# A change to a kernel

A Trainium2 kernel in raw Bass. Each change is traced through the code before it is run; then its result is given, and at the end why.

## The inputs

From the reference program:

~~~python
kernel_name = 'mk_gnn_resnorm_d4_gnn_r64_9af2a5'
~~~

The reference program's inputs, by name, type and shape:

~~~text
x: float32 [10000, 512]
src: int32 [2500]
dst: int32 [2500]
edge_attr_20: float32 [2500, 20]
edge_attr_4: float32 [2500, 4]
edge_attr_64: float32 [2500, 64]
edge_weight: float32 [2500]
L0_gnn_W1: float32 [1088, 512]
L0_gnn_b1: float32 [512]
L0_gnn_W2: float32 [512, 512]
L0_gnn_b2: float32 [512]
L0_gnn_W3: float32 [1024, 512]
L0_gnn_b3: float32 [512]
L0_gnn_W4: float32 [512, 512]
L0_gnn_b4: float32 [512]
L0_gnn_gamma: float32 [512]
L0_gnn_beta: float32 [512]
L1_gnn_W_l: float32 [512, 512]
L1_gnn_b_l: float32 [512]
L1_gnn_W_r: float32 [512, 512]
L1_gnn_gamma: float32 [512]
L1_gnn_beta: float32 [512]
L2_gnn_w_in2f_s: float32 [128, 32]
L2_gnn_w_in2f_v: float32 [128, 32]
L2_gnn_W1: float32 [20, 32]
L2_gnn_b1: float32 [32]
L2_gnn_W2: float32 [32, 192]
L2_gnn_b2: float32 [192]
L2_gnn_w_f2o1_s: float32 [64, 128]
L2_gnn_w_f2o1_v: float32 [64, 128]
L2_gnn_w_f2o2_s: float32 [128, 128]
L2_gnn_w_f2o2_v: float32 [128, 128]
L3_gnn_W: float32 [512, 1536]
~~~

## The kernel

This version passes the check below. Parts that the changes do not touch are left out, as marked.

~~~python
from contextlib import ExitStack, contextmanager
import numpy as np
import concourse.bass as bass
from concourse import mybir
F32 = mybir.dt.float32
I32 = mybir.dt.int32
ALU = mybir.AluOpType
ACT = mybir.ActivationFunctionType
AX_X = mybir.AxisListType.X
P = 128
N = 10000
D = 512
KB = D // P
E = 2500
EDGE_TILES = -(-E // P)
LAST_START = E - P
OVERLAP = (EDGE_TILES - 1) * P - LAST_START
ROWS = 10240
NODE_TILES = ROWS // P
LAST_VALID_TILE = N // P
GROUP = 4
GROUPS = EDGE_TILES // GROUP
EDGE64, EDGE20 = 64, 20
F = 32
B = 128
HEADS = 8
# ... lines 27 to 33 stand in the diff
    pass
def at_rows(index_column):
    return bass.IndirectOffsetOnAxis(ap=index_column, axis=0)
def message_phase(nc, k):
    with phase(nc, "m_") as (sb, ps, sem), ExitStack() as ctx:
        w1 = sb("w1", [P, 2 * KB, D])
        w1a = sb("w1a", [EDGE64, D])
        w2 = sb("w2", [P, KB, D])
        w3b = sb("w3b", [P, KB, D])
        bias = sb("bias", [P, 2, KB])
        attrT = [sb(f"attrT{i}", [EDGE64, D]) for i in range(2)]
        x_in = sb("x_in", [P, 2, 2, D])
        xT = sb("xT", [P, 2, 2, KB, D])
        hidT = [sb("hid1T", [P, 2, KB, D]), sb("hid2T", [P, 2, KB, D])]
# ... lines 48 to 69 left out
        y4, cut = sb("y4", [P, EDGE_TILES, 4]), sb("cut", [P, EDGE_TILES])
# ... lines 71 to 94 left out
        STEPS = CHUNKS // GROUPS
# ... lines 96 to 127 left out
        def _(pool):
# ... lines 129 to 144 left out
            def finish_chunk(c, layer, g, q):
# ... lines 146 to 150 left out
                nc.gpsimd.tensor_tensor(hid_buf(layer, g)[:, q, :], rec[:, c % 2, :], h[:, c % 2, :],
                                        ALU.add).then_inc(hid_done, 1)
            def scatter(n):
# ... lines 154 to 159 left out
                pool.indirect_dma_start(
                    k.sum0[:, :], at_rows(k.unique[:, 1, n:n + 1]),
                    tile_sum[:, n % 2, :], None, compute_op=ALU.add).then_inc(scattered, 16)
# ... lines 163 to 331 left out
        def _(dve):
# ... lines 333 to 346 left out
            def compare(s, same):
# ... lines 348 to 361 left out
                step(nc.vector.tensor_tensor(unique_f[:, s, :], unique_f[:, s, :], col_f[:, s, :], ALU.add))
# ... lines 363 to 366 left out
            def count(n):
                t, part = n // PARTS, n % PARTS
                step(nc.vector.tensor_scalar(counted[:, :], row_i[:, part * (E // PARTS):(part + 1) * (E // PARTS)],
                                             col_f[:, 1, t:t + 1], None, ALU.is_equal, ALU.add,
                                             accum_out=degree[:, part, t:t + 1]))
            def filter_positive(g):
# ... lines 373 to 375 left out
                nc.vector.tensor_scalar(hT[0:F, :], p_F[0:F, :], b1e[:, 0:1], 0.0, ALU.add, ALU.max
                                        ).then_inc(pos_done, 1)
            def filter_softplus(g):
                dve.wait_ge(pos_done, g + 1)
                dve.wait_ge(act_h, 3 * g + 3)
                nc.vector.scalar_tensor_tensor(out=hT[0:F, :], in0=mag[:, :], scalar=-LOG2,
                                               in1=hT[0:F, :], op0=ALU.add, op1=ALU.add).then_inc(h20_done, 1)
# ... lines 383 to 412 left out
            for layer, g, q in slots:
                if g < GROUPS:
# ... lines 415 to 418 left out
                    nc.vector.tensor_scalar(h[:, c % 2, :], p_H[c % 3][:, :], bias[:, layer, q:q + 1], None,
                                            ALU.add).then_inc(h_done, 1)
# ... lines 421 to 433 left out
                    if c % STEPS >= 6:
                        first = GROUP * (c // STEPS) + 2 * (c % STEPS - 6)
                        filter_tile(first)
                        filter_tile(first + 1)
            for part in range(1, PARTS):
                step(nc.vector.tensor_tensor(degree[:, 0, :], degree[:, 0, :], degree[:, part, :], ALU.add))
# ... lines 440 to 447 left out
        def sem(name):
            sems.append(nc.alloc_semaphore(prefix + name))
            return sems[-1]
# ... lines 451 to 454 left out
def row_scale(pool, k, var, mean, tmp, rstd, shift, done, base, norms=1):
    factor, add = (1.0, LN_EPS) if norms == 1 else (1.0 + LN_EPS + LN_EPS ** 2, LN_EPS ** 3)
    nc = k.nc
    pool.sem_inc(k.passed_pool, 1)
    nc.gpsimd.tensor_scalar(tmp, var, factor, add, ALU.mult, ALU.add).then_inc(done, 1)
# ... lines 460 to 464 left out
def dense_phase(nc, k):
    with phase(nc, "d_") as (sb, ps, sem), ExitStack() as ctx:
# ... lines 467 to 469 left out
        xb, y, yn, yg, xbeta, zz, x1, x1T, p_row, p_sq = (
            two("xb"), two("y"), two("yn"), two("yg"), two("xbeta"), two("zz"), two("x1"),
            two("x1T", (P, KB, P)), two("p"), two("psq"))
        stats, mv, small = two("stats", (P, 2, 6)), two("mv", (P, 2, 2)), two("small", (P, 2, 4))
# ... lines 474 to 484 left out
        st2_done, mv2_done, sc2_done, x1_done, x1_turned, x1T_done, p_done, row_done, sq_done, acc_done = (
            sem(n) for n in ("st2", "mv2", "sc2", "x1", "x1_turned", "x1T", "pp", "row", "sq", "acc"))
# ... lines 487 to 507 left out
        def _(sp):
# ... lines 509 to 522 left out
            def store_x1(i, b):
                sp.wait_ge(x1_done, i + 1)
                sp.dma_start(rows(k.x1, i), x1[b][:, :]).then_inc(x1_out[b], 16)
# ... lines 526 to 538 left out
        def _(pe):
# ... lines 540 to 544 left out
            def transposes(out, row, done):
                for c in range(KB):
                    last = nc.tensor.transpose(out[:, c * P:(c + 1) * P], row[:, c * P:(c + 1) * P], k.ident[:, :])
                last.then_inc(done, 1)
            def first(i):
                return isinstance(i, int) and i < 2
            def turn_x1(i, b):
# ... lines 552 to 554 left out
                transposes(p_xT, x1[b], x1_turned)
            def hidden(i, b):
                pe.wait_ge(xT_in[b], landed(i, b))
                if not first(i):
# ... lines 559 to 565 left out
            def root(i, b):
# ... lines 567 to 569 left out
                if not first(i):
# ... lines 571 to 573 left out
            def output(i, b):
# ... lines 575 to 577 left out
                if not first(i):
# ... lines 579 to 582 left out
        def _(act):
            first = lambda i: isinstance(i, int) and i < 2
            for out, row in ((b4_row, k.L0_b4), (gamma_row, k.L0_gamma), (beta_row, k.L0_beta)):
                act.dma_start(out[:, :], row.rearrange("(a n) -> a n", a=1).to_broadcast([P, D])).then_inc(rows_in, 16)
            act.dma_start(w4[:, :, :], k.L0_W4.rearrange("(c p) n -> p c n", p=P)).then_inc(w4_in, 16)
            act.dma_start(wr[:, :, :], k.L1_Wr.rearrange("(c p) n -> p c n", p=P)).then_inc(wr_in, 16)
            def x1_turned_out(i, b):
                act.wait_ge(x1_turned, i + 1)
                if not first(i):
# ... lines 592 to 594 left out
            def normalise_y(i, b):
                act.wait_ge(sc_done, 3 * i + 3)
                if not first(i):
                    act.wait_ge(yg_done, i - 1)
                nc.scalar.activation(yn[b][:, :], y[b][:, :], ACT.Identity, bias=small[b][:, 0, 2:3],
                                     scale=small[b][:, 0, 1:2]).then_inc(yn_done, 1)
            def u_turned_out(i, b):
                act.wait_ge(u_turned, i + 1)
                if not first(i):
# ... lines 604 to 606 left out
            def denominator(i, b):
                act.wait_ge(h_done, i + 1)
                if not first(i):
# ... lines 610 to 615 left out
            def normalise_x1(i, b):
                act.wait_ge(sc2_done, 3 * i + 3)
                if not first(i):
                    act.wait_ge(x1_turned, i - 1)
                    act.wait_ge(x1_out[b], landed(i - 2, b))
                nc.scalar.activation(x1[b][:, :], zz[b][:, :], ACT.Identity, bias=small[b][:, 1, 2:3],
                                     scale=small[b][:, 1, 1:2]).then_inc(x1_done, 1)
            def root_out(i, b):
                act.wait_ge(p_done, i + 1)
                if not first(i):
# ... lines 626 to 632 left out
        def _(dve):
            first = lambda i: isinstance(i, int) and i < 2
            def residual(i, b):
                dve.wait_ge(o_done, i + 1)
                dve.wait_ge(xb_done, i + 1)
                if not first(i):
                    dve.wait_ge(yn_done, i - 1)
                nc.vector.tensor_tensor(y[b][:, :], p_o[b][:, :], xb[b][:, :], ALU.add).then_inc(y_done, 1)
                dve.wait_ge(y_done, i + 1)
                nc.vector.bn_stats(stats[b][:, 0, :], y[b][:, :]).then_inc(st_done, 1)
                dve.wait_ge(st_done, i + 1)
                if not first(i):
                    dve.wait_ge(sc_done, 3 * i - 3)
                dve.sem_inc(k.passed_dve, 1)
                nc.vector.bn_aggr(mv[b][:, 0, :], stats[b][:, 0, :]).then_inc(mv_done, 1)
            def accumulate(i, b):
# ... lines 649 to 655 left out
                for s, part in enumerate((p_row, p_sq)):
                    if valid:
                        nc.vector.tensor_tensor(k.column_acc[0:valid, s, :], k.column_acc[0:valid, s, :],
                                                part[b][0:valid, :], ALU.add).then_inc(acc_done, 1)
            def hidden(i, b):
                dve.wait_ge(h_pre, i + 1)
                dve.wait_ge(z_in[b], landed(i, b))
                if not first(i):
                    dve.wait_ge(step_done, i - 1)
                    dve.wait_ge(u_done, i - 1)
                nc.vector.tensor_tensor(h[b][:, :], p_h[b][:, :], z[b][:, :], ALU.add).then_inc(h_done, 1)
            def second_norm(i, b):
                dve.wait_ge(yg_done, i + 1)
                dve.wait_ge(xbeta_done, i + 1)
                if not first(i):
                    dve.wait_ge(x1_done, i - 1)
                nc.vector.tensor_tensor(zz[b][:, :], yg[b][:, :], xbeta[b][:, :], ALU.add).then_inc(zz_done, 1)
                dve.wait_ge(zz_done, i + 1)
                nc.vector.bn_stats(stats[b][:, 1, :], zz[b][:, :]).then_inc(st2_done, 1)
                dve.wait_ge(st2_done, i + 1)
                if not first(i):
                    dve.wait_ge(sc2_done, 3 * i - 3)
                dve.sem_inc(k.passed_dve, 1)
                nc.vector.bn_aggr(mv[b][:, 1, :], stats[b][:, 1, :]).then_inc(mv2_done, 1)
            def divide(i, b):
                dve.wait_ge(den_done, 2 * i + 2)
                if not first(i):
# ... lines 683 to 691 left out
        def _(pool):
            first = lambda i: isinstance(i, int) and i < 2
# ... lines 694 to 696 left out
            def finish_u(i, b):
                pool.wait_ge(step_done, i + 1)
                if not first(i):
                    pool.wait_ge(u_turned, i - 1)
                nc.gpsimd.tensor_tensor(u[b][:, :], rec[b][:, :], h[b][:, :], ALU.add).then_inc(u_done, 1)
            def add_beta(i, b):
                pool.wait_ge(x_in[b], landed(i, b))
                if not first(i):
                    pool.wait_ge(zz_done, i - 1)
                nc.gpsimd.tensor_tensor(xbeta[b][:, :], x[b][:, :], beta_row[:, :], ALU.add).then_inc(xbeta_done, 1)
            def scale_y(i, b):
                pool.wait_ge(mv_done, i + 1)
                if not first(i):
                    pool.wait_ge(yn_done, i - 1)
                row_scale(pool, k, mv[b][:, 0, 1:2], mv[b][:, 0, 0:1], small[b][:, 0, 0:1], small[b][:, 0, 1:2],
                          small[b][:, 0, 2:3], sc_done, 3 * i)
            def add_b4(i, b):
                pool.wait_ge(x_in[b], landed(i, b))
                if not first(i):
                    pool.wait_ge(y_done, i - 1)
                nc.gpsimd.tensor_tensor(xb[b][:, :], x[b][:, :], b4_row[:, :], ALU.add).then_inc(xb_done, 1)
            def times_gamma(i, b):
                pool.wait_ge(yn_done, i + 1)
                if not first(i):
                    pool.wait_ge(zz_done, i - 1)
                nc.gpsimd.tensor_tensor(yg[b][:, :], yn[b][:, :], gamma_row[:, :], ALU.mult).then_inc(yg_done, 1)
            def scale_x1(i, b):
                pool.wait_ge(mv2_done, i + 1)
                if not first(i):
                    pool.wait_ge(x1_done, i - 1)
                row_scale(pool, k, mv[b][:, 1, 1:2], mv[b][:, 1, 0:1], small[b][:, 1, 0:1], small[b][:, 1, 1:2],
                          small[b][:, 1, 2:3], sc2_done, 3 * i)
            run(pool, [(1, finish_u), (2, scale_y), (2, add_beta), (2, times_gamma), (1, add_b4), (2, scale_x1)])
def aggregate_phase(nc, k):
    with phase(nc, "a_") as (sb, ps, sem), ExitStack() as ctx:
# ... lines 732 to 752 left out
        def _(pool):
            for t in range(EDGE_TILES):
                if t >= 4:
                    pool.wait_ge(x_in[t % 4], 16 * (t // 4))
                pool.indirect_dma_start(k.src_rows_sb[:, t, :], None, k.x1[:, :], at_rows(k.index[:, 0, t:t + 1])
# ... lines 758 to 761 left out
            for t in range(EDGE_TILES):
# ... lines 763 to 765 left out
                pool.indirect_dma_start(k.p[:, :], at_rows(k.unique[:, 1, t:t + 1]), tile_sum[:, t, :], None,
                                        compute_op=ALU.add).then_inc(scattered, 16)
# ... lines 768 to 840 left out
        def _(dve):
            count = [0]
            def correct(part, rows, factor):
                if count[0] >= 2:
                    dve.wait_ge(corrected, count[0] - 1)
                nc.vector.scalar_tensor_tensor(out=k.column_acc[:, part, :], in0=rows, scalar=factor,
                                               in1=k.column_acc[:, part, :], op0=ALU.mult, op1=ALU.add
# ... lines 848 to 872 left out
                                                op0=ALU.mult, op1=ALU.subtract))
            step(nc.vector.tensor_scalar(var[:, :], var[:, :], 0.0, LN_EPS, ALU.max, ALU.add))
            ident = k.ident[:, :].rearrange("p (a f) -> p a f", a=1).to_broadcast([P, KB, P])
            tmp3 = tmp[:, :].rearrange("p (c f) -> p c f", c=KB)
            step(nc.vector.tensor_tensor(tmp3, var[:, :].rearrange("p (c f) -> p c f", c=KB), ident, ALU.mult))
            step(nc.vector.tensor_reduce(compact[:, :], tmp3, AX_X, ALU.add))
            dve.wait_ge(power_done, 1)
            nc.vector.tensor_tensor(diag[:, :].rearrange("p (c f) -> p c f", c=KB), ident,
                                    power[:, :].rearrange("p (c a) -> p c a", a=1).to_broadcast([P, KB, P]),
                                    ALU.mult).then_inc(diag_done, 1)
            dve.wait_ge(power_spread, 1)
            step(nc.vector.tensor_tensor(k.bn_scale[:, :], p_T[0][:, :], gamma[:, :], ALU.mult))
            step(nc.vector.tensor_tensor(mean[:, :], mean[:, :], bl[:, :], ALU.add))
            step(nc.vector.tensor_tensor(mean[:, :], bl[:, :], mean[:, :], ALU.subtract))
# ... lines 887 to 895 stand in the diff
    b = i % PLAIN_BUFS
# ... lines 897 to 926 stand in the diff
    if i >= PLAIN_BUFS:
        pool.wait_ge(k.plain_out, i - PLAIN_BUFS + 1)
    row_scale(pool, k, mv[:, 1:2], mv[:, 0:1], small[:, 0:1], small[:, 1:2], small[:, 2:3], k.plain_sc, 3 * i,
              norms=3)
def plain_row(nc, k, act, i):
    y, small = k.plain_y_rows[i % PLAIN_BUFS], k.plain_small[i % PLAIN_BUFS]
    act.wait_ge(k.plain_sc, 3 * i + 3)
    nc.scalar.activation(y[:, :], y[:, :], ACT.Identity, bias=small[:, 2:3], scale=small[:, 1:2]
                         ).then_inc(k.plain_out, 1)
def edge_rows_phase(nc, k):
    with phase(nc, "e_") as (sb, ps, sem), ExitStack() as ctx:
        T = EDGE_TILES
        ws, wv = sb("ws", [P, F]), sb("wv", [P, F])
        other = [sb(f"other{i}", [P, D]) for i in range(4)]
        a, y, featT = ([sb(f"{n}{i}", [P, D]) for i in range(2)] for n in ("a", "y", "featT"))
        stats, mv, small = ([sb(f"{n}{i}", [P, w]) for i in range(2)] for n, w in (("stats", 6), ("mv", 2), ("small", 4)))
# ... lines 943 to 963 left out
        def _(pool):
            def gather(u):
                if u >= 4:
                    pool.wait_ge(y_done if u - 4 < T else scaled, u - 3)
                table, side = (k.x1, 1) if u < T else (k.p, 0)
# ... lines 969 to 974 left out
            def row(u):
                b = u % 2
                pool.wait_ge(mv_done, u + 1)
                if u >= 2:
                    pool.wait_ge(x2_done, u - 1)
                row_scale(pool, k, mv[b][:, 1:2], mv[b][:, 0:1], small[b][:, 0:1], small[b][:, 1:2],
                          small[b][:, 2:3], sc, 3 * u)
            def scatter(t):
# ... lines 983 to 985 left out
                pool.indirect_dma_start(k.sum2[:, :], at_rows(k.unique[:, 0, t:t + 1]), tile_sum[t % 2][:, :], None,
                                        compute_op=ALU.add).then_inc(scattered, 16)
            for u in range(3):
                gather(u)
            for u in range(2 * T + 6):
# ... lines 991 to 994 left out
                if 1 <= u <= 2 * T:
                    row(u - 1)
# ... lines 997 to 1000 left out
        def _(dve):
            def norm(u):
# ... lines 1003 to 1007 left out
                nc.vector.tensor_tensor(a[b][:, :], a[b][:, :], k.bn_shift[:, :], ALU.add).then_inc(shifted, 1)
# ... lines 1009 to 1016 left out
                nc.vector.scalar_tensor_tensor(out=y[b][:, :], in0=x1_of(u), scalar=2.0, in1=a[b][:, :],
                                               op0=ALU.mult, op1=ALU.add).then_inc(y_done, 1)
                dve.wait_ge(y_done, u + 1)
                nc.vector.bn_stats(stats[b][:, :], y[b][:, :]).then_inc(st, 1)
# ... lines 1021 to 1023 left out
                nc.vector.bn_aggr(mv[b][:, :], stats[b][:, :]).then_inc(mv_done, 1)
            def message(t):
# ... lines 1026 to 1042 left out
                nc.vector.tensor_reduce(e4[:, 0, 1, :], part[b][:, :].rearrange("p (c f) -> p f c", c=3), AX_X,
                                        ALU.add).then_inc(edge_done, 1)
# ... lines 1045 to 1050 left out
        def _(act):
            def x2_row(u):
                b = u % 2
                act.wait_ge(sc, 3 * u + 3)
                nc.scalar.activation(x2_of(u), y[b][:, :], ACT.Identity, bias=small[b][:, 2:3],
                                     scale=small[b][:, 1:2]).then_inc(x2_done, 1)
# ... lines 1057 to 1109 left out
def equivariant_phase(nc, k):
    with phase(nc, "q_") as (sb, ps, sem), ExitStack() as ctx:
        U, BATCH, AHEAD = 2 * EDGE_TILES, 4, 8
        NB = U // BATCH
        LAG = 2 * BATCH
# ... lines 1115 to 1118 left out
        mag, low, logs, pos = (sb(n, [P, BATCH, B]) for n in ("mag", "low", "logs", "pos"))
        y = [sb(f"y{i}", [P, D]) for i in range(2)]
        stats, mv, small = ([sb(f"{n}{i}", [P, w]) for i in range(2)] for n, w in (("stats", 6), ("mv", 2), ("small", 4)))
        p_T = [ps(f"p_T{i}", [2 * F, 4, P]) for i in range(2)]
        p_O, p_R = ([ps(f"p_{n}{i}", [P, D]) for i in range(2)] for n in "OR")
        w_in = sem("w_in")
        sums_in = [sem(f"sums_in{i}") for i in range(AHEAD)]
        turned, turned_out, first_done, first_out, act_steps, pos_done, ssp_done, second_done = (
            sem(n) for n in ("turned", "turned_out", "first", "first_out", "act", "pos", "ssp", "second"))
        y_s, y_done, st, mv_done, sc, x3_done = (sem(n) for n in ("y_s", "y", "st", "mv", "sc", "x3"))
        def rows_of(u):
            return (k.src_rows_sb, k.dst_rows_sb)[u % 2][:, u // 2, :]
        block = ctx.enter_context(nc.Block())
        @block.sync
# ... lines 1133 to 1142 stand in the diff
                if u >= AHEAD:
                    pool.wait_ge(turned, u - AHEAD + 1)
                pool.indirect_dma_start(sums[u % AHEAD][:, :], None, k.sum2[:, :],
                                        at_rows(k.index[:, u % 2, u // 2:u // 2 + 1])).then_inc(sums_in[u % AHEAD], 16)
            def row(u):
                b = u % 2
                pool.wait_ge(mv_done, u + 1)
                if u >= 2:
                    pool.wait_ge(x3_done, u - 1)
                row_scale(pool, k, mv[b][:, 1:2], mv[b][:, 0:1], small[b][:, 0:1], small[b][:, 1:2],
                          small[b][:, 2:3], sc, 3 * u)
# ... lines 1154 to 1167 stand in the diff
            def turn(u):
                pe.wait_ge(sums_in[u % AHEAD], 16 * (u // AHEAD + 1))
                if u >= 2:
                    pe.wait_ge(turned_out, u - 1)
                for c in range(4):
                    last = nc.tensor.transpose(p_T[u % 2][:, c, :], sums[u % AHEAD][:, c * 2 * F:(c + 1) * 2 * F],
                                               k.ident[:, :])
                last.then_inc(turned, 1)
            def first(u):
                pe.wait_ge(turned_out, u + 1)
                if u >= 2:
                    pe.wait_ge(first_out, u - 1)
                nc.tensor.matmul(p_O[u % 2][:, 0:P], w1s[:, :], sumT[u % 2][:, 0, :], start=True, stop=True)
                nc.tensor.matmul(p_O[u % 2][:, P:D], w1v[:, :], sumT[u % 2][:, 1:4, :].rearrange("k c n -> k (c n)"),
# ... lines 1182 to 1193 left out
            for u in range(U + LAG):
                if u + 1 < U:
                    turn(u + 1)
                if u < U:
                    first(u)
                if u >= LAG:
                    second(u - LAG)
        @block.scalar
        def _(act):
# ... lines 1203 to 1218 left out
                for step, (out, in_, func, bias, scale) in enumerate((
                        (mag[:, :, :], outT[n % 3][:, :, 0:B], ACT.Abs, 0.0, 1.0),
                        (low[:, :, :], mag[:, :, :], ACT.Exp, 0.0, -1.0),
                        (logs[:, :, :], low[:, :, :], ACT.Ln, 1.0, 1.0))):
                    nc.scalar.activation(out, in_, func, bias=bias, scale=scale).then_inc(act_steps, 1)
                    act.wait_ge(act_steps, 3 * n + step + 1)
            def x3_row(u):
                b = u % 2
                act.wait_ge(sc, 3 * u + 3)
                nc.scalar.activation(rows_of(u), y[b][:, :], ACT.Identity, bias=small[b][:, 2:3],
                                     scale=small[b][:, 1:2]).then_inc(x3_done, 1)
            turn_out(0)
            for u in range(U + LAG):
                if u + 1 < U:
# ... lines 1233 to 1244 stand in the diff
                nc.vector.tensor_scalar(pos[:, :, :], outT[n % 3][:, :, 0:B], 0.0, None, ALU.max
                                        ).then_inc(pos_done, 1)
                dve.wait_ge(pos_done, n + 1)
                nc.vector.scalar_tensor_tensor(out=outT[n % 3][:, :, 0:B], in0=logs[:, :, :], scalar=-LOG2,
                                               in1=pos[:, :, :], op0=ALU.add, op1=ALU.add).then_inc(ssp_done, 1)
                dve.wait_ge(ssp_done, n + 1)
            def norm(u):
                b = u % 2
                x2, inv = rows_of(u), float(B) ** -0.5
                dve.wait_ge(second_done, u + 1)
                if u >= 2:
                    dve.wait_ge(x3_done, u - 1)
                nc.vector.scalar_tensor_tensor(out=y[b][:, 0:B], in0=p_R[b][:, 0:B], scalar=inv,
                                               in1=x2[:, 0:B], op0=ALU.mult, op1=ALU.add).then_inc(y_s, 1)
                nc.vector.scalar_tensor_tensor(
                    out=y[b][:, B:D].rearrange("p (d c) -> p c d", c=3),
                    in0=p_R[b][:, B:D].rearrange("p (c d) -> p c d", c=3), scalar=inv,
                    in1=x2[:, B:D].rearrange("p (d c) -> p c d", c=3), op0=ALU.mult, op1=ALU.add
                    ).then_inc(y_done, 1)
                dve.wait_ge(y_s, u + 1)
                dve.wait_ge(y_done, u + 1)
                nc.vector.bn_stats(stats[b][:, :], y[b][:, :]).then_inc(st, 1)
                dve.wait_ge(st, u + 1)
                if u >= 2:
                    dve.wait_ge(sc, 3 * u - 3)
                nc.vector.bn_aggr(mv[b][:, :], stats[b][:, :]).then_inc(mv_done, 1)
            for u in range(U + LAG):
                if u % BATCH == 1 and 1 <= u // BATCH <= NB:
                    n = u // BATCH - 1
                    dve.wait_ge(act_steps, 3 * n + 3)
# ... lines 1275 to 1286 stand in the diff
        prod = sb("prod", [P, D])
        diag = sb("diag", [HEADS, HEADS, P])
        away = [sb(f"away{i}", [P, P]) for i in range(2)]
        cand = sb("cand", [P, HEADS, P])
        tile_max, known = ([sb(f"{n}{i}", [P, HEADS]) for i in range(2)] for n in ("tile_max", "known"))
        p_T = [ps(f"p_T{i}", [P, D]) for i in range(2)]
        p_q, p_k, p_w = ps("p_q", [P, D]), ps("p_k", [P, D]), ps("p_w", [HEADS, P])
        p_all = ps("p_all", [P, HEADS, P])
        w_in, known_in, max_gone = sem("w_in"), sem("known_in"), sem("max_gone")
        turned, turned_out, q_done, k_done, q_out, prod_done, aw_done, aw_turned, diag_done, spread = (
            sem(n) for n in ("turned", "turned_out", "q_done", "k_done", "q_out", "prod", "aw", "aw_turned", "diag", "spread"))
        away_done, cand_done, tile_max_done, merged = (sem(n) for n in ("away", "cand", "tile_max", "merged"))
        block = ctx.enter_context(nc.Block())
        @block.sync
# ... lines 1301 to 1309 stand in the diff
            def turn(t):
                for s, rows in enumerate((k.src_rows_sb, k.dst_rows_sb)):
                    if t >= 1:
                        pe.wait_ge(turned_out, 2 * t - 1 + s)
                    for c in range(KB):
                        last = nc.tensor.transpose(p_T[s][:, c * P:(c + 1) * P], rows[:, t, c * P:(c + 1) * P],
                                                   k.ident[:, :])
                    last.then_inc(turned, 1)
            def scores(t):
                pe.wait_ge(aw_done, t + 1)
                if t:
                    pe.wait_ge(diag_done, t)
                nc.tensor.transpose(p_w[:, :], k.scores[:, t, :], k.ident[:, :]).then_inc(aw_turned, 1)
            def spread_scores(t):
# ... lines 1324 to 1355 left out
        def _(act):
# ... lines 1357 to 1360 left out
                nc.scalar.activation(srcT[t % 2][:, :, :], p_T[0][:, :].rearrange("p (c n) -> p c n", c=KB), ACT.Copy
                                     ).then_inc(turned_out, 1)
                act.wait_ge(turned, 2 * t + 2)
                nc.scalar.activation(k.dst_rows_sb[:, t, :], p_T[1][:, :], ACT.Copy).then_inc(turned_out, 1)
            turn_out(0)
            for t in range(T):
                if t >= 2:
                    act.wait_ge(cand_done, t - 1)
                same = k.same_src[:, t, :] if t < T - 1 else k.same_src_last[:, :]
                nc.scalar.activation(away[t % 2][:, :], same, ACT.Copy, bias=-BIG, scale=BIG).then_inc(away_done, 1)
                act.wait_ge(q_done, t + 1)
                if t >= 2:
                    act.wait_ge(prod_done, t - 1)
                nc.scalar.activation(q[t % 2][:, :], p_q[:, :], ACT.Copy, scale=float(HD) ** -0.5).then_inc(q_out, 1)
# ... lines 1375 to 1382 stand in the diff
                dve.wait_ge(known_in, 16 * (t + 1))
                nc.vector.tensor_tensor(known[t % 2][:, :], known[t % 2][:, :], tile_max[t % 2][:, :], ALU.max
                                        ).then_inc(merged, 1)
            def tile_maximum(t):
                dve.wait_ge(spread, t + 1)
                dve.wait_ge(away_done, t + 1)
                if t:
                    dve.wait_ge(tile_max_done, t)
                nc.vector.tensor_tensor(cand[:, :, :], p_all[:, :, :],
                                        away[t % 2][:, :].rearrange("p (a e) -> p a e", a=1)
                                        .to_broadcast([P, HEADS, P]), ALU.add).then_inc(cand_done, 1)
                dve.wait_ge(cand_done, t + 1)
                if t >= 2:
                    dve.wait_ge(merged, t - 1)
                nc.vector.tensor_reduce(tile_max[t % 2][:, :], cand[:, :, :], AX_X, ALU.max).then_inc(tile_max_done, 1)
                dve.wait_ge(tile_max_done, t + 1)
            for t in range(T + 1):
                if t < T:
                    dve.wait_ge(k_done, t + 1)
                    dve.wait_ge(q_out, t + 1)
                    if t:
                        dve.wait_ge(aw_done, t)
                    nc.vector.tensor_tensor(prod[:, :], p_k[:, :], q[t % 2][:, :], ALU.mult).then_inc(prod_done, 1)
                    dve.wait_ge(prod_done, t + 1)
                    nc.vector.tensor_reduce(k.scores[:, t, :], prod[:, :].rearrange("p (h f) -> p h f", h=HEADS), AX_X,
                                            ALU.add).then_inc(aw_done, 1)
                if t:
                    tile_maximum(t - 1)
                    merge(t - 1)
                if t < T:
                    dve.wait_ge(aw_turned, t + 1)
                    if t:
                        dve.wait_ge(spread, t)
                    nc.vector.tensor_tensor(
# ... lines 1417 to 1438 stand in the diff
        T = EDGE_TILES
        top = sb("top", [P, T, HEADS])
        weight = sb("weight", [P, T, HEADS])
        both = [sb(f"both{i}", [P, ATT]) for i in range(2)]
        tile_sum = [sb(f"tile_sum{i}", [P, ATT]) for i in range(2)]
        PLAIN = 3 * T
        p_v, p_S, p_W = ([ps(f"p_{n}{i}", [P, D]) for i in range(2)] for n in "vSW")
        top_in = [sem(f"top_in{i}") for i in range(4)]
        v_done, less, weighed, weights_in, both_done, s_done, s_out, scattered = (
            sem(n) for n in ("done", "less", "weighed", "weights_in", "both", "s_done", "s_out", "scattered"))
        block = ctx.enter_context(nc.Block())
        @block.sync
# ... lines 1451 to 1458 stand in the diff
        @block.gpsimd
        def _(pool):
            for t in range(T):
                if t >= 4:
                    pool.wait_ge(top_in[t % 4], 16 * (t // 4))
                pool.indirect_dma_start(top[:, t, :], None, k.max3[:, :], at_rows(k.index[:, 0, t:t + 1])
# ... lines 1465 to 1471 stand in the diff
                pool.indirect_dma_start(k.sum3[:, :], at_rows(k.unique[:, 0, t:t + 1]), tile_sum[t % 2][:, :], None,
                                        compute_op=ALU.add).then_inc(scattered, 16)
            plain_row_scale(nc, k, pool, PLAIN + T - 1)
            pool.wait_ge(scattered, 16 * T)
        @block.tensor
        def _(pe):
            def tile_sums(t):
                pe.wait_ge(both_done, t + 1)
                pe.wait_ge(weights_in, t + 1)
                if t >= 2:
                    pe.wait_ge(s_out, 2 * t - 2)
                nc.tensor.matmul(p_S[t % 2][:, :], k.same_src[:, t, :], both[t % 2][:, 0:D], start=True, stop=True)
                nc.tensor.matmul(p_W[t % 2][:, 0:HEADS], k.same_src[:, t, :], both[t % 2][:, D:ATT], start=True,
                                 stop=True).then_inc(s_done, 1)
# ... lines 1486 to 1494 left out
            tile_sums(T - 1)
        @block.vector
        def _(dve):
            for t in range(T):
                dve.wait_ge(top_in[t % 4], 16 * (t // 4 + 1))
                nc.vector.tensor_tensor(top[:, t, :], k.scores[:, t, :], top[:, t, :], ALU.subtract).then_inc(less, 1)
            for t in range(T):
                dve.wait_ge(v_done, t + 1)
                dve.wait_ge(weighed, t + 1)
                if t >= 2:
                    dve.wait_ge(s_done, t - 1)
                nc.vector.tensor_copy(both[t % 2][:, D:ATT], weight[:, t, :]).then_inc(weights_in, 1)
                nc.vector.tensor_tensor(
                    both[t % 2][:, 0:D].rearrange("p (h f) -> p h f", h=HEADS),
# ... lines 1509 to 1514 stand in the diff
            for t in range(T):
                act.wait_ge(less, t + 1)
                nc.scalar.activation(weight[:, t, :], top[:, t, :], ACT.Exp).then_inc(weighed, 1)
            for t in range(T):
                act.wait_ge(s_done, t + 1)
                if t >= 2:
# ... lines 1521 to 1527 stand in the diff
        T = EDGE_TILES
        sums = [sb(f"sums{i}", [P, ATT]) for i in range(4)]
        inv = [sb(f"inv{i}", [P, HEADS]) for i in range(2)]
        y, out = ([sb(f"{n}{i}", [P, D]) for i in range(2)] for n in ("y", "out"))
        stats, mv, small = ([sb(f"{n}{i}", [P, w]) for i in range(2)] for n, w in (("stats", 6), ("mv", 2), ("small", 4)))
        sums_in = [sem(f"sums_in{i}") for i in range(4)]
        inv_done, att, y_done, st, mv_done, sc, out_done, gone = (
            sem(n) for n in ("inv", "att", "y", "st", "mv", "sc", "out", "gone"))
        block = ctx.enter_context(nc.Block())
        @block.gpsimd
        def _(pool):
            def gather(t):
                if t >= 4:
                    pool.wait_ge(att, t - 3)
# ... lines 1542 to 1545 left out
            for t in range(T + 2):
                if t + 3 < T:
                    gather(t + 3)
                if t < T:
# ... lines 1550 to 1553 left out
                    row_scale(pool, k, mv[b][:, 1:2], mv[b][:, 0:1], small[b][:, 0:1], small[b][:, 1:2],
                              small[b][:, 2:3], sc, 3 * t)
                if 0 <= t - 1 < T:
                    pool.wait_ge(out_done, t)
                    if t >= 2:
                        pool.wait_ge(gone, 16 * (t - 1))
                    pool.indirect_dma_start(k.out[:, :], at_rows(k.unique[:, 0, t - 1:t]), out[(t - 1) % 2][:, :], None
                                            ).then_inc(gone, 16)
            pool.wait_ge(gone, 16 * T)
        @block.vector
        def _(dve):
            for t in range(T):
# ... lines 1566 to 1579 left out
                nc.vector.tensor_tensor(y[b][:, :], y[b][:, :], k.src_rows_sb[:, t, :], ALU.add).then_inc(y_done, 1)
                dve.wait_ge(y_done, t + 1)
                nc.vector.bn_stats(stats[b][:, :], y[b][:, :]).then_inc(st, 1)
# ... lines 1583 to 1585 left out
                nc.vector.bn_aggr(mv[b][:, :], stats[b][:, :]).then_inc(mv_done, 1)
        @block.scalar
        def _(act):
            for t in range(T):
                b = t % 2
                act.wait_ge(sc, 3 * t + 3)
                if t >= 2:
                    act.wait_ge(gone, 16 * (t - 1))
                nc.scalar.activation(out[b][:, :], y[b][:, :], ACT.Identity, bias=small[b][:, 2:3],
                                     scale=small[b][:, 1:2]).then_inc(out_done, 1)
TABLES = [("sum0", D), ("x1", D), ("p", D), ("sum2", 8 * F), ("sum3", ATT), ("max3", HEADS)]
# ... lines 1597 to 1601 left out
def build(nc, args, out, debug=None):
# ... lines 1603 to 1613 left out
    k.cut = args["edge_weight_t"]
# ... lines 1615 to 1641 left out
    k.sum0, k.x1, k.p, k.sum2, k.sum3, k.max3 = (
        kinds.get(name) if name in kinds else nc.dram_tensor(name, [ROWS, width], F32).ap() for name, width in TABLES)
    with ExitStack() as ctx:
        ctx.enter_context(nc.allow_non_contiguous_dma(reason="bias columns and strided weights"))
        sb = lambda name, shape, dt=F32: ctx.enter_context(nc.sbuf_tensor(name, shape, dt))
        sem = lambda name: ctx.enter_context(nc.semaphore(name))
        k.ident, k.ones, k.minus_half = sb("ident", [P, P]), sb("ones", [P, P]), sb("minus_half", [P, 4])
        k.index, k.unique = sb("index", [P, 2, EDGE_TILES], I32), sb("unique", [P, 2, EDGE_TILES], I32)
        k.inv_degree, k.share, k.minus_share = (
            sb(n, [P, EDGE_TILES]) for n in ("inv_degree", "share", "minus_share"))
        k.same_src, k.same_dst = sb("same_src", [P, EDGE_TILES, P]), sb("same_dst", [P, EDGE_TILES, P])
        k.same_src_last = sb("same_src_last", [P, P])
        k.filters = sb("filters", [P, EDGE_TILES, 8, F])
        k.filters_done, k.w3a_in, k.acc_zero, k.half_set, k.passed_dve, k.passed_pool = (
            sem(n) for n in ("filters_done", "w3a_in", "acc_zero", "half_set", "passed_dve", "passed_pool"))
        k.column_acc = sb("column_acc", [P, 2, D])
        with nc.sbuf_tensor("w3a", [P, KB, D], F32) as w3a:
            k.w3a = w3a
            message_phase(nc, k)
            dense_phase(nc, k)
        k.bn_scale, k.bn_shift = sb("bn_scale", [P, D]), sb("bn_shift", [P, D])
        k.src_rows_sb, k.dst_rows_sb = sb("src_rows_sb", [P, EDGE_TILES, D]), sb("dst_rows_sb", [P, EDGE_TILES, D])
# ... lines 1664 to 1676 stand in the diff
        k.wv = sb("wv", [P, KB, D])
        scores_phase(nc, k)
        values_phase(nc, k)
        attended_rows_phase(nc, k)
def kernel(**inputs):
    import concourse.bacc as _bacc
    from concourse.bass_utils import run_bass_kernel_spmd as _run
    a = {n: np.asarray(v) for n, v in inputs.items()}
    def edges(v):
        return np.concatenate([v[:(EDGE_TILES - 1) * P], v[LAST_START:]])
    x = np.zeros((ROWS, D), a["x"].dtype)
    x[:N] = a["x"]
    arrays = {
        "x": x,
# ... lines 1691 to 1709 left out
~~~

## The check

Each version is built for the chip and then run in the instruction-level simulator with its race detector on. The run must end, and the outputs must be finite and agree with the reference within bounds. A version can fail by a data race, a semaphore race, a deadlock, NaN or inf, wrong values, a read of memory that it has not written, or a refusal by the build. The simulator fills memory that was never written with NaN and refuses most reads of bytes that still belong to an earlier tile.

## Change 1, to the kernel above

~~~diff
--- before.py
+++ after.py
@@ -27,7 +27,8 @@
 HD = D // HEADS
 ATT = D + HEADS
 LN_EPS = 1e-5
-PLAIN_BUFS = 3
+PLAIN_BUFS = 4
+PLAIN_LAG = PLAIN_BUFS + 1
 LOG2 = 0.6931471805599453
 BIG = 3.0e38
 class Shared:
@@ -887,9 +888,9 @@
             step(nc.vector.tensor_tensor(mean[:, :], mean[:, :], k.bn_scale[:, :], ALU.mult))
             step(nc.vector.tensor_tensor(k.bn_shift[:, :], mean[:, :], beta[:, :], ALU.add))
 def plain_load(nc, k, sp, i):
-    b = i % 2
-    if i >= 2:
-        sp.wait_ge(k.plain_y, i - 1)
+    b = i % PLAIN_BUFS
+    if i >= PLAIN_BUFS:
+        sp.wait_ge(k.plain_y, i - PLAIN_BUFS + 1)
     sp.dma_start(k.plain_p_rows[b][:, :], k.p[i * P:(i + 1) * P, :]).then_inc(k.plain_p_in[b], 16)
     sp.dma_start(k.plain_x1_rows[b][:, :], k.x1[i * P:(i + 1) * P, :]).then_inc(k.plain_x1_in[b], 16)
 def plain_store(nc, k, sp, i):
@@ -897,30 +898,32 @@
     sp.wait_ge(k.plain_out, i + 1)
     sp.dma_start(k.out[i * P:(i + 1) * P, :], k.plain_y_rows[b][:, :]).then_inc(k.plain_gone[b], 16)
 def plain_scale(nc, k, pool, i):
-    b = i % 2
-    pool.wait_ge(k.plain_p_in[b], 16 * (i // 2 + 1))
+    b = i % PLAIN_BUFS
+    pool.wait_ge(k.plain_p_in[b], 16 * (i // PLAIN_BUFS + 1))
     nc.gpsimd.tensor_tensor(k.plain_p_rows[b][:, :], k.plain_p_rows[b][:, :], k.bn_scale[:, :], ALU.mult
                             ).then_inc(k.plain_scaled, 1)
+def plain_shift(nc, k, engine, i):
+    a = k.plain_p_rows[i % PLAIN_BUFS]
+    engine.wait_ge(k.plain_scaled, i + 1)
+    engine.tensor_tensor(a[:, :], a[:, :], k.bn_shift[:, :], ALU.add).then_inc(k.plain_shifted, 1)
 def plain_norm(nc, k, dve, i):
-    b = i % 2
-    a, y = k.plain_p_rows[b], k.plain_y_rows[i % PLAIN_BUFS]
-    dve.wait_ge(k.plain_scaled, i + 1)
-    nc.vector.tensor_tensor(a[:, :], a[:, :], k.bn_shift[:, :], ALU.add).then_inc(k.plain_shifted, 1)
+    b = i % PLAIN_BUFS
+    a, y = k.plain_p_rows[b], k.plain_y_rows[b]
     dve.wait_ge(k.plain_shifted, i + 1)
     nc.vector.scalar_tensor_tensor(out=a[:, :], in0=a[:, :], scalar=0.01, in1=a[:, :], op0=ALU.mult, op1=ALU.max
                                    ).then_inc(k.plain_leaky, 1)
     dve.wait_ge(k.plain_leaky, i + 1)
-    dve.wait_ge(k.plain_x1_in[b], 16 * (i // 2 + 1))
+    dve.wait_ge(k.plain_x1_in[b], 16 * (i // PLAIN_BUFS + 1))
     if i >= PLAIN_BUFS:
-        dve.wait_ge(k.plain_gone[i % PLAIN_BUFS], 16 * (i // PLAIN_BUFS))
+        dve.wait_ge(k.plain_gone[b], 16 * (i // PLAIN_BUFS))
     nc.vector.scalar_tensor_tensor(out=y[:, :], in0=k.plain_x1_rows[b][:, :], scalar=2.0, in1=a[:, :],
                                    op0=ALU.mult, op1=ALU.add).then_inc(k.plain_y, 1)
     dve.wait_ge(k.plain_y, i + 1)
-    nc.vector.bn_stats(k.plain_stats[b][:, :], y[:, :]).then_inc(k.plain_st, 1)
+    nc.vector.bn_stats(k.plain_stats[i % 2][:, :], y[:, :]).then_inc(k.plain_st, 1)
     dve.wait_ge(k.plain_st, i + 1)
     if i >= 2:
         dve.wait_ge(k.plain_sc, 3 * i - 3)
-    nc.vector.bn_aggr(k.plain_mv[b][:, :], k.plain_stats[b][:, :]).then_inc(k.plain_mv_done, 1)
+    nc.vector.bn_aggr(k.plain_mv[i % 2][:, :], k.plain_stats[i % 2][:, :]).then_inc(k.plain_mv_done, 1)
 def plain_row_scale(nc, k, pool, i):
     mv, small = k.plain_mv[i % 2], k.plain_small[i % PLAIN_BUFS]
     pool.wait_ge(k.plain_mv_done, i + 1)
@@ -1133,10 +1136,10 @@
         def _(sp):
             for out, w in ((w1s, k.L2_o1s), (w1v, k.L2_o1v), (w2s, k.L2_o2s), (w2v, k.L2_o2v)):
                 sp.dma_start(out[:, :], w).then_inc(w_in, 16)
-            for u in range(U):
-                plain_load(nc, k, sp, u)
-                if u >= 3:
-                    plain_store(nc, k, sp, u - 3)
+            for i in range(U // 2):
+                plain_load(nc, k, sp, i)
+                if i >= PLAIN_LAG:
+                    plain_store(nc, k, sp, i - PLAIN_LAG)
         @block.gpsimd
         def _(pool):
             def gather(u):
@@ -1154,14 +1157,15 @@
             for u in range(AHEAD):
                 gather(u)
             for u in range(U + LAG):
-                if u < U:
-                    plain_scale(nc, k, pool, u)
-                if u >= LAG:
-                    row(u - LAG)
+                if u < U and u % 2 == 0:
+                    plain_scale(nc, k, pool, u // 2)
+                if u > LAG:
+                    row(u - LAG - 1)
                 if u + AHEAD < U:
                     gather(u + AHEAD)
-                if 1 <= u <= U:
-                    plain_row_scale(nc, k, pool, u - 1)
+                if u < U and u % 2 == 1:
+                    plain_row_scale(nc, k, pool, u // 2)
+            row(U - 1)
         @block.tensor
         def _(pe):
             pe.wait_ge(w_in, 64)
@@ -1233,12 +1237,13 @@
                     turn_out(u + 1)
                 if u < U:
                     first_product_out(u)
-                if u >= LAG:
-                    x3_row(u - LAG)
-                if 1 <= u <= U:
-                    plain_row(nc, k, act, u - 1)
+                if u > LAG:
+                    x3_row(u - LAG - 1)
+                if 2 <= u <= U and u % 2 == 0:
+                    plain_row(nc, k, act, u // 2 - 1)
                 if u < U and u % BATCH == BATCH - 1:
                     logarithms(u // BATCH)
+            x3_row(U - 1)
         @block.vector
         def _(dve):
             def softplus(n):
@@ -1275,12 +1280,13 @@
                     softplus(n)
                 if u >= LAG:
                     norm(u - LAG)
-                if u < U:
-                    plain_norm(nc, k, dve, u)
+                if u < U and u % 2 == 0:
+                    plain_shift(nc, k, nc.vector, u // 2)
+                    plain_norm(nc, k, dve, u // 2)
 def scores_phase(nc, k):
     with phase(nc, "s_") as (sb, ps, sem), ExitStack() as ctx:
         T = EDGE_TILES
-        PLAIN = 2 * T
+        PLAIN = T
         wqk = sb("wqk", [P, KB, 2 * D])
         srcT = [sb(f"srcT{i}", [P, KB, P]) for i in range(2)]
         q = [sb(f"q{i}", [P, D]) for i in range(2)]
@@ -1301,9 +1307,9 @@
         def _(sp):
             sp.dma_start(wqk[:, :, :], k.L3_W[:, 0:2 * D].rearrange("(c p) n -> p c n", p=P)).then_inc(w_in, 16)
             sp.dma_start(k.wv[:, :, :], k.L3_W[:, 2 * D:3 * D].rearrange("(c p) n -> p c n", p=P)).then_inc(w_in, 16)
-            for i in range(PLAIN, PLAIN + T):
+            for i in range(PLAIN, PLAIN + 2 * T):
                 plain_load(nc, k, sp, i)
-                plain_store(nc, k, sp, i - 3)
+                plain_store(nc, k, sp, i - PLAIN_LAG)
             sp.wait_ge(w_in, 32)
         @block.tensor
         def _(pe):
@@ -1375,8 +1381,10 @@
                 if t + 1 < T:
                     turn_out(t + 1)
                 if t >= 2:
-                    plain_row(nc, k, act, PLAIN + t - 2)
-            plain_row(nc, k, act, PLAIN + T - 2)
+                    plain_row(nc, k, act, PLAIN + 2 * t - 4)
+                    plain_row(nc, k, act, PLAIN + 2 * t - 3)
+            for i in range(PLAIN + 2 * T - 4, PLAIN + 2 * T):
+                plain_row(nc, k, act, i)
         @block.vector
         def _(dve):
             def merge(t):
@@ -1417,22 +1425,29 @@
                         diag[:, :, :], p_w[:, :].rearrange("h (a e) -> h a e", a=1).to_broadcast([HEADS, HEADS, P]),
                         k.ident[0:HEADS, 0:HEADS].rearrange("h (g a) -> h g a", a=1).to_broadcast([HEADS, HEADS, P]),
                         ALU.mult).then_inc(diag_done, 1)
-                    plain_norm(nc, k, dve, PLAIN + t)
+                    plain_norm(nc, k, dve, PLAIN + 2 * t)
+                    plain_norm(nc, k, dve, PLAIN + 2 * t + 1)
         @block.gpsimd
         def _(pool):
-            plain_scale(nc, k, pool, PLAIN)
+            def scale_and_shift(t):
+                for i in (PLAIN + 2 * t, PLAIN + 2 * t + 1):
+                    plain_scale(nc, k, pool, i)
+                    plain_shift(nc, k, nc.gpsimd, i)
+            scale_and_shift(0)
             for t in range(T):
                 if t:
+                    plain_row_scale(nc, k, pool, PLAIN + 2 * t - 2)
+                    plain_row_scale(nc, k, pool, PLAIN + 2 * t - 1)
                     pool.wait_ge(max_gone, 16 * t)
                 pool.indirect_dma_start(known[t % 2][:, :], None, k.max3[:, :], at_rows(k.index[:, 0, t:t + 1])
                                         ).then_inc(known_in, 16)
-                if t:
-                    plain_row_scale(nc, k, pool, PLAIN + t - 1)
                 if t + 1 < T:
-                    plain_scale(nc, k, pool, PLAIN + t + 1)
+                    scale_and_shift(t + 1)
                 pool.wait_ge(merged, t + 1)
                 pool.indirect_dma_start(k.max3[:, :], at_rows(k.unique[:, 0, t:t + 1]), known[t % 2][:, :], None
                                         ).then_inc(max_gone, 16)
+            plain_row_scale(nc, k, pool, PLAIN + 2 * T - 2)
+            plain_row_scale(nc, k, pool, PLAIN + 2 * T - 1)
             pool.wait_ge(max_gone, 16 * T)
 def values_phase(nc, k):
     with phase(nc, "v_") as (sb, ps, sem), ExitStack() as ctx:
@@ -1451,8 +1466,8 @@
         def _(sp):
             for i in range(PLAIN, PLAIN + T):
                 plain_load(nc, k, sp, i)
-                plain_store(nc, k, sp, i - 3)
-            for i in range(PLAIN + T - 3, PLAIN + T):
+                plain_store(nc, k, sp, i - PLAIN_LAG)
+            for i in range(PLAIN + T - PLAIN_LAG, PLAIN + T):
                 plain_store(nc, k, sp, i)
             for b in range(PLAIN_BUFS):
                 sp.wait_ge(k.plain_gone[b], 16 * len(range(b, NODE_TILES, PLAIN_BUFS)))
@@ -1465,7 +1480,8 @@
                                         ).then_inc(top_in[t % 4], 16)
             for t in range(T):
                 plain_scale(nc, k, pool, PLAIN + t)
-                plain_row_scale(nc, k, pool, PLAIN + t - 1)
+                if t:
+                    plain_row_scale(nc, k, pool, PLAIN + t - 1)
                 pool.wait_ge(s_out, 2 * t + 2)
                 if t:
                     pool.wait_ge(scattered, 16 * t)
@@ -1509,6 +1525,7 @@
                     p_v[t % 2][:, :].rearrange("p (h f) -> p h f", h=HEADS),
                     weight[:, t, :].rearrange("p (h a) -> p h a", a=1).to_broadcast([P, HEADS, HD]), ALU.mult
                     ).then_inc(both_done, 1)
+                plain_shift(nc, k, nc.vector, PLAIN + t)
                 plain_norm(nc, k, dve, PLAIN + t)
         @block.scalar
         def _(act):
@@ -1521,7 +1538,8 @@
                     act.wait_ge(scattered, 16 * (t - 1))
                 nc.scalar.activation(tile_sum[t % 2][:, 0:D], p_S[t % 2][:, :], ACT.Copy).then_inc(s_out, 1)
                 nc.scalar.activation(tile_sum[t % 2][:, D:ATT], p_W[t % 2][:, 0:HEADS], ACT.Copy).then_inc(s_out, 1)
-                plain_row(nc, k, act, PLAIN + t - 1)
+                if t:
+                    plain_row(nc, k, act, PLAIN + t - 1)
             plain_row(nc, k, act, PLAIN + T - 1)
 def attended_rows_phase(nc, k):
     with phase(nc, "o_") as (sb, ps, sem), ExitStack() as ctx:
@@ -1664,13 +1682,13 @@
         k.scores = sb("scores", [P, EDGE_TILES, HEADS])
         aggregate_phase(nc, k)
         edge_rows_phase(nc, k)
-        k.plain_p_rows, k.plain_x1_rows = ([sb(f"plain_{n}{i}", [P, D]) for i in range(2)] for n in ("p", "x1"))
         k.plain_stats, k.plain_mv = (
             [sb(f"plain_{n}{i}", [P, w]) for i in range(2)] for n, w in (("stats", 6), ("mv", 2)))
-        k.plain_y_rows, k.plain_small = (
-            [sb(f"plain_{n}{i}", [P, w]) for i in range(PLAIN_BUFS)] for n, w in (("y", D), ("small", 4)))
-        k.plain_p_in, k.plain_x1_in = ([sem(f"plain_{n}{i}") for i in range(2)] for n in ("p_in", "x1_in"))
-        k.plain_gone = [sem(f"plain_gone{i}") for i in range(PLAIN_BUFS)]
+        k.plain_p_rows, k.plain_x1_rows, k.plain_y_rows, k.plain_small = (
+            [sb(f"plain_{n}{i}", [P, w]) for i in range(PLAIN_BUFS)]
+            for n, w in (("p", D), ("x1", D), ("y", D), ("small", 4)))
+        k.plain_p_in, k.plain_x1_in, k.plain_gone = (
+            [sem(f"plain_{n}{i}") for i in range(PLAIN_BUFS)] for n in ("p_in", "x1_in", "gone"))
         k.plain_scaled, k.plain_shifted, k.plain_leaky, k.plain_y, k.plain_st, k.plain_mv_done, k.plain_sc, k.plain_out = (
             sem("plain_" + n) for n in ("scaled", "shifted", "leaky", "y_done", "st", "mv_done", "sc", "out"))
         equivariant_phase(nc, k)
~~~

### Trace

1. The diff, hunk by hunk.
 - Constants: `PLAIN_BUFS` 3 to 4, new `PLAIN_LAG = PLAIN_BUFS + 1` = 5.
 - `plain_load`: `plain_p_rows`, `plain_x1_rows` and their semaphores are indexed modulo 4; the reuse wait on `plain_y` becomes i - 3.
 - `plain_scale`, new `plain_shift` (VectorE or GpSimd), `plain_norm`: rows modulo 4, `plain_stats` and `plain_mv` still modulo 2.
 - Equivariant phase: sync loads `U // 2` rows and stores `i - PLAIN_LAG`; GpSimd, ScalarE and VectorE do a plain tile every second u; `row` and `x3_row` run one trip later.
 - Scores phase: `PLAIN = T`, two plain tiles per trip, shift on GpSimd.
 - Values phase: store lag 5, tail of 5 stores, `if t:` guards, shift on VectorE.
 - `build`: 4 buffers of p, x1, y, small; 4 semaphores each of p_in, x1_in, gone.

2. Tile ranges. E = 2500 gives `EDGE_TILES` = 20, so T = 20, U = 40, LAG = 8, `NODE_TILES` = 80. Equivariant loads 0..19, scores loads 20..59, values loads 60..79. All 80 tiles are covered once. Stores: equivariant 0..14, scores 15..54, values 55..74 and then 75..79. Each store happens once, and the final wait counts 16 * 20 per `plain_gone[b]`, which matches.

3. Space in the equivariant phase, whose total may be near the limit. Persistent bytes per partition: ident, ones, minus_half, index, unique and three [P,20] = 1600; same_src and same_dst 20480; same_src_last 512; filters 20480; column_acc 4096; bn_scale and bn_shift 4096; src and dst rows 81920; scores 640; plain stats, mv and small 128; plain p, x1, y 12 * 2048 = 24576. The sum is 158528. The phase itself, with the unprinted `sums`, `sumT`, `outT` and weights sized from their uses: 8192 + 4096 + 24576 + 2048, plus mag/low/logs/pos 8192, y 4096, small tiles 96, makes 51296. The total is 209824. The Trainium skill gives about 208 KiB usable, 212992. About 3168 bytes remain, enough for padding. The scores phase is 158528 + 8192 + about 36000, lower still.

4. Operand legality. `plain_shift` on `nc.gpsimd` reads `plain_p_rows` and `bn_shift`, both SBUF, and writes SBUF. No PSUM operand reaches GpSimd, which the Trainium skill forbids. The shift waits `k.plain_scaled, i + 1`, so the in-place add follows the scale even within GpSimd. Closed.

5. Row buffers p and x1. Does load i overwrite rows still in use? `sp.wait_ge(k.plain_y, i - PLAIN_BUFS + 1)` for i = 4 is `plain_y >= 1`: tile 0's y write, which reads both p and x1 of slot 0, has completed. For i = 19 it is 16, tile 15. The p_in waits for i = 4 need 32 on slot 0, reached only by that second load. Closed.

6. Stats and mv modulo 2. `bn_aggr(i)` waits `plain_sc >= 3 * i - 3`, which is the end of row scale i - 2, the last reader of that mv slot. In scores, norm(20) needs 57 and norm(21) needs 60; equivariant's 20 row scales leave 60. For later trips GpSimd does row scales 20+2t-2 and 20+2t-1 at the start of trip t, before its `merged` wait; VectorE needs them only in its trip t. No cycle there.

7. y buffers. `plain_norm(i)` for i >= 4 runs `dve.wait_ge(k.plain_gone[b], 16 * (i // PLAIN_BUFS))`, that is, store i - 4 has finished. Sync issues store i - 4 after load i + 1, because `plain_store(nc, k, sp, i - PLAIN_LAG)` with lag 5 pairs load j with store j - 5. Question: does load i + 1 always exist inside the same phase?
 - First trip: norm(4) needs `plain_gone[0] >= 16`, store 0. Sync issues load 5, whose wait is `plain_y >= 2`, then store 0 after `plain_out >= 1`. It proceeds.
 - Middle trip: norm(10) needs `plain_gone[2] >= 32`, stores 2 and 6. Store 6 comes with load 11, which waits `plain_y >= 8`. It proceeds.
 - Last trip: norm(19) at u = 38 needs `plain_gone[3] >= 16 * 4 = 64`, stores 3, 7, 11 and 15. The loop `for i in range(U // 2)` ends at i = 19 with store 14. Slot 3 has received stores 3, 7 and 11 only: 48.
 
 Store 15 is issued by scores' first plain trip, load 20.

8. Can sync reach store 15 while VectorE sits in norm(19)? In scores, sync's first instruction is `sp.dma_start(wqk[:, :, :], ...)`, then `k.wv`, then `plain_load` of 20, then store 15. `wv` and `wqk` (8192 + 16384 bytes) are allocated after the equivariant phase's own tiles are released, so they would be expected to occupy that phase's bytes. The code between phases, in `phase`, is left out. If it holds every engine at the phase's end, sync waits for VectorE and VectorE waits for store 15: a cycle. If it let sync run on, the wqk and wv DMAs would be unordered with equivariant tiles still in use, such as `sums`. The previous version's sync could not have been allowed such overwriting and still pass. The ends of the printed blocks, for example `pool.wait_ge(max_gone, 16 * T)` and `sp.wait_ge(w_in, 32)`, also fit a join at each block's end.

9. Was the former version free of the cross-phase need? It had 3 buffers and store i - 3. norm(39) needed store 36, and sync's last trip, u = 39, issued exactly store 36. The need stayed inside the phase. With lag 5 and 4 buffers, it is one store short.

10. What else stops with norm(19)? `plain_norm(19)` stands in VectorE's trip u = 38. Its trips 39 to 47, with `norm(31)` onwards and the last softplus, never come. GpSimd then stalls at `row`, waiting on `mv_done`, or at row scale 19. No later instruction of VectorE or ScalarE inside this phase increments `plain_gone[3]`; only sync's stores do. The hang therefore does not depend on the schedule.

11. The same gap in scores: norm(59) needs `plain_gone[3] >= 16 * 14`, stores 3 to 55, while scores ends with store 54. In values, norm(79) needs store 75, and the tail loop starts at `PLAIN + T - PLAIN_LAG` = 75 in the same block, so that one closes.

12. Remaining places, briefly. Equivariant `row(u - LAG - 1)` for u = 9..47 covers 0..38, and `row(U - 1)` covers 39; `x3_row` matches. Equivariant `plain_row` at u = 2, 4, .., 40 covers 0..19. Scores `plain_row` covers 20..55 in the loop and 56..59 after it. Values row scales and rows begin at 60 after the guards and end at 79. All counts agree.

13. Weighing. The arithmetic, space and slot indexing hold. The certain fault is the count of step 7: VectorE in the equivariant phase waits for 64 on `plain_gone[3]` where only 48 can arrive before the phase ends. The one reservation is the unprinted phase boundary; without a join there, a race would be the alternative. The forecast is a deadlock in the equivariant phase.

Verdict before the run: it deadlocks (chance of passing: 5 in 100).

### Result

The version deadlocked.

~~~text
DeadlockException: Deadlock detected!
simulate(): machine quiescent with 33 timeline(s) still parked — deadlock:
  core 0 I-10224: parked on SemWait { wait: SyncWait { sync_type: semaphore, id: 117, ant_name: Some("plain_gone3"), wait_mode: sem_ge_imm, wait_value: Some(64), wait_reg: None }, receive_overhead_ns: 7 }
  core 0 I-10337: parked on SemWait { wait: SyncWait { sync_type: semaphore, id: 97, ant_name: Some("barrier_Pool_Activation_PE_DVE_SP_release"), wait_mode: sem_ge_imm, wait_value: Some(1), wait_reg: None }, receive_overhead_ns: 0 }
  core 0 I-8471: parked on SemWait { wait: SyncWait { sync_type: semaphore, id: 123, ant_name: Some("plain_mv_done"), wait_mode: sem_ge_imm, wait_value: Some(20), wait_reg: None }, receive_overhead_ns: 8 }
  core 0 I-9156: parked on SemWait { wait: SyncWait { sync_type: semaphore, id: 144, ant_name: Some("q_y"), wait_mode: sem_ge_imm, wait_value: Some(32), wait_reg: None }, receive_overhead_ns: 29 }
[cut]
~~~

## Trying a fix

Step 7 found it: the wait for 64 on `plain_gone3` is `plain_norm` of tile 19, while store 14 ends the phase. Waits on `plain_mv_done` 20 and `q_y` 32 follow; scores repeats it (step 11). A lag of `PLAIN_BUFS` supplies stores 15 and 55 in time.

~~~diff
--- before.py
+++ after.py
@@ -29,5 +29,5 @@
 LN_EPS = 1e-5
 PLAIN_BUFS = 4
-PLAIN_LAG = PLAIN_BUFS + 1
+PLAIN_LAG = PLAIN_BUFS
 LOG2 = 0.6931471805599453
 BIG = 3.0e38
~~~

Load 19 now brings store 15, load 59 brings store 55, and values stores 56 to 75 and then 76 to 79, so every reuse wait is met inside its phase. The new risk is that sync waits for `plain_out` one tile earlier: load 25 stands behind store 20, which needs ScalarE's trip 2 in scores. The printed waits show no cycle there. The left-out lines, and a race that the deadlock hid, remain the doubt. Chance of passing: 85 in 100.

The patched version passed the check.

The pass, with no run on a chip, bears out the wait arithmetic of the cause. The patch cures the fault in equivariant and scores alike and keeps the four buffers. It gives up one tile of slack: load i + 1 now stands behind store i - 4, not store i - 5. Another place is an extra store after the loop in equivariant and in scores, with the next phase's first store skipped. No other part was tested alone.

## Why change 1 failed

The rule comes from the code: a wait needs its increments issued before the join that the waiting engine must reach. Before the change, the store lag equalled the number of y buffers, so the store that a tile's reuse wait needed came directly after that tile's own load, in the same phase. A chip would hang too, since the Trainium skill lists unsatisfiable semaphore waits as a cause of hangs (not run).

The trace in hindsight. Steps 7, 9 and 11 decide the case and hold on a recount: the stores that each last tile awaits, the old pairing of tile 39 with store 36, and the second gap in scores.

Step 8 rested on the left-out `phase` and argued that engines join; the barrier wait in the message supports that. Step 10 left two stalls open for GpSimd; the message shows the wait for `plain_mv_done` 20, which is row scale 19. Step 3 rested on unprinted tile sizes; the program was built and simulated, so space did not refuse it.

In the patched version equivariant ends with store 15 and scores with store 55, so both gaps are closed.

To carry over. When a change alters the buffer count or store lag of a stream that crosses phases joined by a barrier, compute the last tile's slot-reuse wait in each phase and check that every store it counts is issued in that phase or an earlier one.
